# Patch embedding, two attention layers and an expert layer, pipelined over chunks

A Trainium2 kernel in raw Bass, and a series of changes to it. Each change is traced through the code, then its result is given.

The batch of 32 is cut into `NCH` = 8 chunks of `G` = 4 items, and each chunk passes through patch embedding, two attention blocks, a router and eight experts. Every engine walks the same list `ORDER`; an entry's lag says which chunk it works on, so one iteration holds steps of several chunks at once, and `run_steps` issues only the steps that the engine owns. TensorE writes many intermediate products to the single PSUM bank `pM`, and `pm_free` makes it wait for the reader of the previous use named in `PM_BEFORE`. ScalarE and VectorE empty the banks into SBUF, Pool does element-wise SBUF work such as saving `h1` and `zz` into `h1k` and `zzk`, and SP moves data to and from DRAM. Counting semaphores, mostly compared with counts worked out from `c`, carry the ordering between engines.

## The inputs

The reference program's inputs, by name, type and shape:

~~~text
x: float32 [32, 1, 64, 1000]
cls_tok: float32 [1, 1, 64]
L0_tok_weight: float32 [1600, 64]
L0_tok_bias: float32 [64]
L0_attn_Wqk: float32 [128, 64]
L0_attn_Wv: float32 [64, 64]
L0_attn_Wpos: float32 [8, 3]
L0_attn_bpos: float32 [8]
L0_attn_Wproj: float32 [64, 64]
L0_attn_bproj: float32 [64]
L0_attn_gating: float32 [8]
L0_ffn_ln1_w: float32 [64]
L0_ffn_ln2_w: float32 [64]
L0_ffn_wq: float32 [64, 64]
L0_ffn_wk: float32 [32, 64]
L0_ffn_wv: float32 [32, 64]
L0_ffn_wo: float32 [64, 64]
L0_ffn_router_w: float32 [8, 64]
L0_ffn_w1: float32 [8, 170, 64]
L0_ffn_w2: float32 [8, 64, 170]
L0_ffn_w3: float32 [8, 170, 64]
~~~

## The kernel

This version passes the check below. Parts that the changes do not touch are left out, as marked.

~~~python
from contextlib import ExitStack
import numpy as np
import concourse.bass as bass
from concourse import mybir
B, HP, WX = 32, 64, 1000
PW, SW = 25, 12
NP = (WX - PW) // SW + 1
T = NP + 1
TP = T + 1
C = 64
G = 4
NCH = B // G
GT = G * TP
H1, D1 = 8, 8
H2, KV2, D2 = 4, 2, 16
NE, HID = 8, 170
NPAIR = NE // 2
TILES = 12
HT_ROWS = 114
BANK = 512
QK1, V1C, QKV2, ROT2, ROUT, W1C = 0, 512, 576, 704, 800, 808
NSPLIT = W1C + TILES * HT_ROWS
IDENT, FOLD, COSC, SINC, MROW, MCOL, TRI, DIST, HMASK, CEND = 0, 128, 192, 288, 384, 552, 720, 784, 1033, 1036
WPOS, BPOS, GATE, BPROJ, SEND = 0, 24, 32, 40, 104
BPATCH, CLS, LN1W, LN2W, PEND = 0, 1, 2, 3, 4
WPROJ, WOUT, W3C, FEND = 0, 128, 256, 256 + TILES * HT_ROWS
LN_EPS, RMS_EPS = 1e-5, 1e-6
MAGIC = 1597463007.0
ORDER = (
    ("queries", 0, 0), ("queries", 0, 1), ("values1", 0), ("queries", 0, 2), ("queries", 0, 3),
    ("tile", 3, 6), ("position", 0),
    ("s1", 0, 0, 0), ("s1", 0, 0, 1), ("proj2a", 2), ("tile", 3, 7), ("mt1", 0, 0), ("proj2b", 2),
    ("s1", 0, 1, 0), ("st1", 0, 0, 0), ("s1", 0, 1, 1), ("st1", 0, 0, 1),
    ("patch", -1, 0), ("rms", 2), ("patch", -1, 1), ("patch", -1, 2), ("mt1", 0, 1), ("av1", 0, 0),
    ("s1", 0, 2, 0), ("st1", 0, 1, 0), ("s1", 0, 2, 1), ("st1", 0, 1, 1),
    ("patch", -1, 3), ("patch", -1, 4), ("gelu", -1), ("tile", 3, 8), ("mt1", 0, 2), ("av1", 0, 1), ("tokens", -1),
    ("xt3", 2),
    ("s1", 0, 3, 0), ("st1", 0, 2, 0), ("s1", 0, 3, 1), ("st1", 0, 2, 1),
    ("logits", 2), ("tile", 3, 9), ("mt1", 0, 3), ("av1", 0, 2), ("ln1", -1),
    ("st1", 0, 3, 0), ("st1", 0, 3, 1), ("tile", 3, 10), ("av1", 0, 3),
    ("router", 2), ("tile", 3, 11), ("xt1", -1), ("sum", 3),
    ("rst", 1), ("yt1", 0), ("v2", 1), ("keep_sum", 2), ("keep_h1", 1), ("fwt", 2, 0), ("fwt", 2, 1),
    ("s2", 1, 0), ("proj1a", 0), ("mt2", 1, 0), ("proj1b", 0),
    ("s2", 1, 1), ("st2", 1, 0), ("tile", 2, 0), ("ln2", 0), ("mt2", 1, 1), ("av2", 1, 0),
    ("s2", 1, 2), ("st2", 1, 1), ("tile", 2, 1), ("fwt", 2, 2), ("mt2", 1, 2), ("av2", 1, 1), ("xt2", 0),
    ("s2", 1, 3), ("st2", 1, 2), ("tile", 2, 2), ("p2a", 0), ("mt2", 1, 3), ("av2", 1, 2), ("p2b", 0),
    ("st2", 1, 3), ("tile", 2, 3), ("av2", 1, 3), ("rope", 0), ("fwt", 2, 3),
    ("tile", 2, 4), ("yt2", 1), ("tile", 2, 5),
)
FIRST = min(lag for _, lag, *_ in ORDER)
LOOP_FROM = max(lag for _, lag, *_ in ORDER)
LOOP_TO, LAST = NCH + FIRST, NCH + LOOP_FROM
PM_BEFORE = {
    "patch": (("proj2b", -3), ("position", -1)),
    "tokens": (("patch", 0),),
    "xt1": (("logits", -3), ("tokens", 0)),
    "values1": (("fwt3", -3), ("p2b", -1), ("xt1", 0)),
    "position": (("values1", 0),),
    "proj1a": (("fwt1", -2), ("rst", -1), ("xt1", 1)),
    "proj1b": (("proj1a", 0),),
    "xt2": (("fwt2", -2), ("proj1b", 0)),
    "p2a": (("xt2", 0),),
    "p2b": (("p2a", 0),),
    "rst": (("xt1", 2), ("logits", -1)),
    "proj2a": (("position", 2), ("fwt3", -1)),
    "proj2b": (("proj2a", 0),),
    "xt3": (("tokens", 3), ("proj2b", 0)),
    "logits": (("xt3", 0),),
    "fwt0": (("rst", 1), ("logits", 0)),
    "fwt1": (("fwt0", 0),),
    "fwt2": (("proj1b", 2), ("fwt1", 0)),
    "fwt3": (("p2b", 2), ("fwt2", 0)),
}
def exists(c):
    return not isinstance(c, int) or 0 <= c < NCH
def later(c):
    return not isinstance(c, int) or c > 0
def run_steps(i, steps):
    for step, lag, *args in ORDER:
        if step in steps and exists(i - lag):
            steps[step](i - lag, *args)
# ... lines 82 to 90 left out
def build_program(nc, x, w_patch, w_split, w_full, w2, consts, small, chan, out):
    F = mybir.dt.float32
    R = mybir.dt.float32r
    BF = mybir.dt.bfloat16
    I32 = mybir.dt.int32
    ALU = mybir.AluOpType
    ACT = mybir.ActivationFunctionType
    AX = mybir.AxisListType.X
    ctx = ExitStack()
    with ctx:
        def sb(name, shape, dt=F):
            return ctx.enter_context(nc.sbuf_tensor(name, shape, dt))
        def sem(name):
            return ctx.enter_context(nc.semaphore(name))
# ... lines 105 to 112 left out
        ch = sb("ch", [128, PEND])
        identb = sb("identb", [128, 128], BF)
        maskb = sb("maskb", [128, 2, 2 * TP], BF)
        ident = cs[:, IDENT:IDENT + 128]
        fold = cs[:, FOLD:FOLD + C]
        pos_a = sb("pos_a", [T, H1, T])
        pos_b = sb("pos_b", [T, H1, T])
        pos_s = sb("pos_s", [T, 6, H1])
        pos_t = sb("pos_t", [128, H1, T])
        one_g, pos_sum = pos_s[:, 4], pos_s[:, 5]
        xs = sb("xs", [128, 2, WX])
        emb = sb("emb", [128, 2, T])
        res = sb("res", [T, G, C])
        resb = sb("resb", [T, G, C])
        xt1 = sb("xt1", [128, G, TP], R)
        def norm_tiles(name, n):
            return dict(bst=sb(name + "_bst", [T, G, 6]), bsum=sb(name + "_bsum", [T, G, 4]),
                        mv=sb(name + "_mv", [T, G, 2]), v=sb(name + "_v", [T, n]), y=sb(name + "_y", [T, n]),
                        a=sb(name + "_a", [T, n]), b=sb(name + "_b", [T, n]), yn=sb(name + "_yn", [T, G, C]),
                        ysp=sb(name + "_ysp", [T, G, 2, C], R))
        n1, n2, n3 = norm_tiles("ln1", G), norm_tiles("ln2", 2 * G), norm_tiles("rms", G)
        hi = sb("hi", [128, 4, GT], R)
        qk1 = sb("qk1", [128, 4, GT], R)
        qm1 = sb("qm1", [128, 2, TP], R)
        v1 = sb("v1", [128, G, H1, 32])
        pv = sb("pv", [T, H1, G, D1])
        nm1 = sb("nm1", [T, 8])
        mx1 = sb("mx1", [T, 2, 128], R)
        ex1 = sb("ex1", [128, 2, 2, 4 * TP])
        avt1 = sb("avt1", [128, G, 2 * TP])
        den1 = sb("den1", [T, 4, G, H1])
        y2a = sb("y2a", [T, G, C])
        yta = sb("yta", [128, 2, TP])
        h1 = sb("h1", [T, G, C])
        zz = sb("zz", [T, G, C])
        xt2 = sb("xt2", [128, G, TP], R)
        rp1 = sb("rp1", [T, G, 96])
        rp2 = sb("rp2", [T, G, 96])
        rp = sb("rp", [T, G, 96])
        rph = sb("rph", [T, G, 96], R)
        rs = sb("rs", [T, G, 6, 64], R)
        v2n = sb("v2n", [T, G, KV2, D2])
        qk2 = sb("qk2", [128, 3, GT], R)
        qm2 = sb("qm2", [128, 2, TP], R)
        v2 = sb("v2", [128, G, KV2, 32])
        nm2 = sb("nm2", [T, 4])
        mx2 = sb("mx2", [T, 2, 128], R)
        ex2 = sb("ex2", [128, 2, 2, 2 * TP])
        avt2 = sb("avt2", [128, G, TP])
        den2 = sb("den2", [T, G, H2])
        y2b = sb("y2b", [T, G, C])
        ytb = sb("ytb", [128, 2, TP])
        h1k = sb("h1k", [T, G, C])
        zzk = sb("zzk", [T, G, C])
        zero = sb("zero", [T, 1, 1])
        x1 = sb("x1", [T, G, C])
        sq = sb("sq", [T, G, C])
        rr = sb("rr", [T, G, C])
        xt3 = sb("xt3", [128, G, TP], R)
        rt = sb("rt", [T, 8, G, NE])
        cmp1 = sb("cmp1", [T, G, NE, NE])
        cmp2 = sb("cmp2", [T, G, NE, NE])
        rsm = sb("rsm", [T, 4, G])
        fw = sb("fw", [T, G, NE, C])
        xte = sb("xte", [128, G, TP], R)
        fwt = sb("fwt", [128, NPAIR, G, TP])
        th = sb("th", [HT_ROWS, GT])
        gb = sb("gb", [HT_ROWS, 2, GT])
        hid = sb("hid", [HT_ROWS, 4, GT])
        yd = sb("yd", [128, GT])
        ot = sb("ot", [T, G, C])
        pM = ctx.enter_context(nc.psum_tensor("pM", [128, BANK], F))
        pS = ctx.enter_context(nc.psum_tensor("pS", [128, 2, BANK], F))
        pT = ctx.enter_context(nc.psum_tensor("pT", [128, 2, BANK], F))
        pG = ctx.enter_context(nc.psum_tensor("pG", [128, BANK], F))
        pU = ctx.enter_context(nc.psum_tensor("pU", [128, BANK], F))
        pY = ctx.enter_context(nc.psum_tensor("pY", [128, BANK], F))
# ... lines 190 to 198 left out
        resb_done = sem("resb_done")
        for n, name, steps in ((n1, "ln1", 15), (n2, "ln2", 15), (n3, "rms", 12)):
            n.update(stat=sem(name + "_stat"), per=steps, yn_done=sem(name + "_yn_done"),
                     yh_done=sem(name + "_yh_done"), ysp_done=sem(name + "_ysp_done"),
# ... lines 203 to 207 left out
        def attention_semaphores(a):
            return {name: sem(f"{name}{a}") for name in
                    ("s_ps", "nm_done", "mh_done", "mx_done", "mt_ps", "qm_done", "st_ps", "ex_done", "av_ps",
                     "avt_done")}
# ... lines 212 to 239 left out
        RT, MIX = 13, 7
        def bc(ap, shape):
            return ap.broadcast_to(shape)
        block = ctx.enter_context(nc.Block())
        @block.sync
        def _(sp):
            def load_images(c):
                src = x[bass.ds(c * G, G), 0].rearrange("(q b) h t -> (b h) q t", b=2)
                sp.dma_start(xs[:, :, :], src).then_inc(ld_x, 16)
            def patch(c, part):
                if part == 0 and later(c):
                    sp.wait_ge(patch_ps, c)
                    load_images(c)
            def store(c):
                sp.wait_ge(ot_done, c + 1)
                sp.dma_start(out[bass.ds(c * G, G)].rearrange("b t d -> t b d"), ot[:, :, :]).then_inc(stored, 16)
# ... lines 256 to 260 left out
            sp.dma_start(ws[:, :], w_split).then_inc(ld_w[4], 16)
            sp.dma_start(wf[:, :], w_full).then_inc(ld_w[5], 16)
            sp.dma_start(w2s[:, :, :], w2).then_inc(ld_w[6], 16)
            pipeline(sp, {"patch": patch, "sum": store})
            sp.wait_ge(stored, 16 * NCH)
        @block.tensor
        def _(pe):
            def mm(o, l, r, start=True, stop=True):
                return nc.tensor.matmul(o, l, r, start=start, stop=stop)
            def split_mm(o, cols, r):
                mm(o, wh[:, cols], r, stop=False)
                return mm(o, wl[:, cols], r, start=False)
            def split_mm_t(o, stacked, cols):
                mm(o, stacked, wh[:, cols], stop=False)
                return mm(o, stacked, wl[:, cols], start=False)
            pm_readers = {
                "values1": (v1_done, 1, 1), "position": (pv_done, 1, 1), "patch": (emb_done, 1, 1),
                "tokens": (res_done, 1, 1), "xt1": (n1["xt_done"], 1, 1), "proj1a": (yta_done, 1, 1),
                "proj1b": (h1_done, 1, 1), "xt2": (n2["xt_done"], 1, 1), "p2a": (v2n_done, 1, 1),
                "p2b": (rpb_done, 1, 1), "rst": (rst_done, 3, 3), "proj2a": (ytb_done, 1, 1),
                "proj2b": (x1_done, 1, 1), "xt3": (n3["xt_done"], 1, 1), "logits": (rt_dve, RT, 2),
                "fwt0": (fwt_done, 4, 1), "fwt1": (fwt_done, 4, 2), "fwt2": (fwt_done, 4, 3),
                "fwt3": (fwt_done, 4, 4),
            }
            def pm_free(use, c):
                for before, other in PM_BEFORE[use]:
                    if exists(c + other):
                        signal, per, n = pm_readers[before]
                        pe.wait_ge(signal, (c + other) * per + n)
                        return
            def patch(c, part):
                if part == 0:
                    if isinstance(c, int) and c == 0:
                        pe.wait_ge(ld_w[0], 16)
                    pe.wait_ge(ld_x, 16 * c + 16)
                    pm_free("patch", c)
                for j in range(5 * part, 5 * part + 5):
# ... lines 298 to 300 left out
            def tokens(c):
                pe.wait_ge(emb_done, c + 1)
                for q in range(2):
                    last = nc.tensor.transpose(pM[0:T, q * 128:q * 128 + 128], emb[:, q, :], ident)
                last.then_inc(tok_ps, 1)
# ... lines 306 to 315 left out
            def queries(c, t):
                pe.wait_ge(n1["xt_done"], c + 1)
                if t < 2:
                    if not isinstance(c, int) or c > 1:
# ... lines 320 to 327 left out
                split_mm(quads[t][:, 0:GT], slice(QK1 + t * 128, QK1 + t * 128 + 128),
                         xt1[:, :, :].rearrange("p b t -> p (b t)")).then_inc(qk1_ps, 1)
            def values1(c):
                pm_free("values1", c)
                for b in range(G):
                    last = split_mm_t(pM[0:T, b * C:b * C + C], xt1[:, b, 0:T], slice(V1C, V1C + C))
                last.then_inc(v1_ps, 1)
            def position(c):
                pm_free("position", c)
                pe.wait_ge(v1_done, c + 1)
                for h in range(H1):
                    last = mm(pM[0:T, h * 32:h * 32 + 32], pos_t[:, h, :], v1[:, :, h, 0:D1])
                last.then_inc(pv_ps, 1)
            def s1(c, b, half):
                if half == 0:
                    if b == 0:
# ... lines 344 to 353 left out
                last.then_inc(a1["s_ps"] if half else s1_half, 1)
            def st1(c, b, half):
                if half == 0:
                    pe.wait_ge(a1["qm_done"], c * G + b + 1)
# ... lines 358 to 367 left out
            def maxima_t(a, mx):
                def step(c, b):
                    pe.wait_ge(a["mx_done"], c * G + b + 1)
                    for t in range(2):
                        last = nc.tensor.transpose(pS[:, 0, t * TP:t * TP + T], mx[:, t].bitcast(F), ident[0:T, 0:T])
                    last.then_inc(a["mt_ps"], 1)
                return step
            def av1(c, b):
                pe.wait_ge(a1["ex_done"], c * G + b + 1)
                for t in range(2):
                    for j in range(4):
                        at = (j // 2 * 2 + t) * TP
                        last = mm(pT[32 * j:32 * j + 32, 0, t * TP:t * TP + TP], v1[:, b, 4 * t + j, :],
                                  ex1[:, b % 2, j % 2, at:at + TP])
                last.then_inc(a1["av_ps"], 1)
            def yt1(c):
                pe.wait_ge(a1["avt_done"], c * G + G)
                for b in range(G):
                    for t in range(2):
                        at = (b % 2) * 256 + t * 128
                        last = nc.tensor.transpose(pS[0:T, b // 2, at:at + 128], avt1[:, b, t * TP:t * TP + T], ident)
                last.then_inc(yt1_ps, 1)
            def projection(name, y_done, y, yt_ps, yt, yt_done, pr_ps, w):
                def to_rows(c):
                    pm_free(name + "a", c)
                    pe.wait_ge(y_done, c + 1)
                    for q in range(2):
                        last = nc.tensor.transpose(pM[:, q * TP:q * TP + T],
                                                   y[:, 2 * q:2 * q + 2].rearrange("p b c -> p (b c)"), ident[0:T, 0:T])
                    last.then_inc(yt_ps, 1)
                def project(c):
                    pe.wait_ge(yt_done, c + 1)
                    if isinstance(c, int) and c == 0:
                        pe.wait_ge(ld_w[5], 16)
                    for q in range(2):
                        last = mm(pM[0:T, q * 128:q * 128 + 128], yt[:, q, 0:T], wf[:, w:w + 128])
                    last.then_inc(pr_ps, 1)
                return to_rows, project
            proj1a, proj1b = projection("proj1", y2a_done, y2a, yta_ps, yta, yta_done, pra_ps, WPROJ)
            proj2a, proj2b = projection("proj2", y2b_done, y2b, ytb_ps, ytb, ytb_done, prb_ps, WOUT)
            def p2a(c):
                pe.wait_ge(n2["xt_done"], c + 1)
                pm_free("p2a", c)
                for b in range(G):
                    last = split_mm_t(pM[0:T, b * 128:b * 128 + 128], xt2[:, b, 0:T], slice(QKV2, QKV2 + 128))
                last.then_inc(p2a_ps, 1)
            def p2b(c):
                pm_free("p2b", c)
                for b in range(G):
                    last = split_mm_t(pM[0:T, b * 96:b * 96 + 96], xt2[:, b, 0:T], slice(ROT2, ROT2 + 96))
                last.then_inc(p2b_ps, 1)
            def rst(c):
                pe.wait_ge(rs_act, c + 1)
                pe.wait_ge(rs_pool, c + 1)
                if exists(c + 1):
                    pe.wait_ge(a1["avt_done"], (c + 1) * G + G)
                else:
                    pe.wait_ge(a2["avt_done"], c * G)
                for t, o in enumerate((quads[2], quads[3], pM)):
                    if t == 2:
                        pm_free("rst", c)
                    for b in range(G):
                        last = nc.tensor.transpose(o[:, b * TP:b * TP + T],
                                                   rs[:, b, 2 * t:2 * t + 2].rearrange("p a c -> p (a c)").bitcast(F),
                                                   ident[0:T, 0:T])
                    last.then_inc(rst_ps, 1)
            def s2(c, b):
                if b == 0:
                    pe.wait_ge(rst_done, c * 3 + 3)
# ... lines 437 to 451 left out
                last.then_inc(a2["s_ps"], 1)
            def st2(c, b):
                pe.wait_ge(a2["qm_done"], c * G + b + 1)
                if b > 0:
# ... lines 456 to 465 left out
                last.then_inc(a2["st_ps"], 1)
            def av2(c, b):
                pe.wait_ge(a2["ex_done"], c * G + b + 1)
                if b == 0:
                    pe.wait_ge(v2_done, c + 1)
                for h in range(H2):
                    i, t = h // 2, h % 2
                    last = mm(pT[32 * h:32 * h + 32, 0, 0:TP], v2[:, b, i, :], ex2[:, b % 2, i, t * TP:t * TP + TP])
                last.then_inc(a2["av_ps"], 1)
            def yt2(c):
                pe.wait_ge(a2["avt_done"], c * G + G)
                for b in range(G):
                    last = nc.tensor.transpose(pS[0:T, 0, b * 128:b * 128 + 128], avt2[:, b, 0:T], ident)
                last.then_inc(yt2_ps, 1)
            def logits(c):
                pe.wait_ge(n3["xt_done"], c + 1)
                for b in range(G):
                    last = split_mm_t(pM[0:T, b * NE:b * NE + NE], xt3[:, b, 0:T], slice(ROUT, ROUT + NE))
                last.then_inc(lg_ps, 1)
            def fwt_step(c, p):
                pm_free(f"fwt{p}", c)
                pe.wait_ge(fw_done, c + 1)
                for b in range(G):
                    last = nc.tensor.transpose(pM[:, b * TP:b * TP + T],
                                               fw[:, b, 2 * p:2 * p + 2].rearrange("p e c -> p (e c)"), ident[0:T, 0:T])
                last.then_inc(fwt_ps, 1)
            def down(c, k, last_pair):
# ... lines 493 to 499 left out
                last.then_inc(down_done, 1)
            def tile(c, k):
                if k == 0:
                    pe.wait_ge(kept, c + 1)
# ... lines 504 to 515 left out
                mm(pU[0:HT_ROWS, 0:GT], wf[:, W3C + k * HT_ROWS:W3C + k * HT_ROWS + HT_ROWS],
                   fwt[:, k // 3].rearrange("p b t -> p (b t)")).then_inc(u_ps, 1)
                if k >= 2 and k % 2 == 0:
                    down(c, k - 2, False)
            def expert_sum(c):
                down(c, TILES - 2, True)
                pe.wait_ge(yd_done, c + 1)
                for b in range(G):
                    last = mm(pG[0:T, b * C:b * C + C], yd[:, b * TP:b * TP + T], fold)
                last.then_inc(o_ps, 1)
# ... lines 526 to 530 left out
            def start():
                pe.wait_ge(w_low_done, 3)
                pe.wait_ge(pos_act, 3)
# ... lines 534 to 542 left out
        def _(act):
            def copy(o, i):
                return nc.scalar.activation(o, i, ACT.Copy)
            def gelu(c):
                act.wait_ge(patch_ps, c + 1)
                nc.scalar.activation(emb[:, :, 1:T], pM[:, 0:2 * NP].rearrange("p (q n) -> p q n", q=2), ACT.Gelu,
                                     bias=ch[:, BPATCH:BPATCH + 1]).then_inc(emb_done, 1)
            def highs(n):
                def step(c):
                    act.wait_ge(n["yn_done"], c + 1)
                    copy(n["ysp"][:, :, 0], n["yn"][:, :, :]).then_inc(n["yh_done"], 1)
                return step
            def stacked(n, dst):
                def step(c):
                    act.wait_ge(n["xt_ps"], c + 1)
                    if dst is xt3 and later(c):
                        act.wait_ge(kept, c)
                    copy(dst[:, :, 0:T],
                         pM[:, 0:GT].rearrange("p (b t) -> p b t", b=G)[:, :, 0:T]).then_inc(n["xt_done"], 1)
                return step
            def queries(c, t):
                act.wait_ge(qk1_ps, c * 4 + t + 1)
                nc.scalar.activation(hi[:, t], quads[t][:, 0:GT], ACT.Identity,
                                     bias=cs[:, HMASK + 2:HMASK + 3] if t >= 2 else 0.0).then_inc(hi_done, 1)
            def position(c):
                act.wait_ge(pv_ps, c + 1)
                copy(pv[:, :, :, :].rearrange("p h b d -> p (h b d)"), pM[0:T, 0:G * C]).then_inc(pv_done, 1)
            def exps(a, ex, width, scale, c, b):
                act.wait_ge(a["st_ps"], c * G + b + 1)
                if b >= 2 or later(c):
                    act.wait_ge(a["av_ps"], c * G + b - 1)
                nc.scalar.activation(ex[0:T, b % 2, :, 0:width], pT[0:T, :, 0:width], ACT.Exp,
                                     scale=scale).then_inc(a["ex_done"], 1)
            def exps1(c, b, half):
                if half == 1:
                    exps(a1, ex1, 4 * TP, D1 ** -0.5, c, b)
            def exps2(c, b):
                exps(a2, ex2, 2 * TP, D2 ** -0.5, c, b)
            def values(a, avt, width):
                def step(c, b):
                    act.wait_ge(a["av_ps"], c * G + b + 1)
                    copy(avt[:, b, 0:width], pT[:, 0, 0:width]).then_inc(a["avt_done"], 1)
                return step
            def mixed(ps, yt, done):
                def step(c):
                    act.wait_ge(ps, c + 1)
                    copy(yt[:, :, 0:T], pM[:, 0:2 * TP].rearrange("p (q t) -> p q t", q=2)[:, :, 0:T]).then_inc(done, 1)
                return step
            def p2a(c):
                act.wait_ge(rpa_done, c + 1)
                copy(v2n[:, :, :, :], pM[0:T].rearrange("p (b n) -> p b n", b=G)[:, :, 96:128]
                     .rearrange("p b (k d) -> p b k d", k=KV2)).then_inc(v2n_done, 1)
            def rope(c):
                act.wait_ge(rp_done, c + 1)
                if later(c):
                    act.wait_ge(rst_ps, c * 3)
                heads = rp[:, :, :].rearrange("p b (h d) -> p b h d", d=D2)
                copy(rph[:, :, :], rp[:, :, :]).then_inc(rph_done, 1)
                copy(rs[:, :, :, 0:16], heads)
                copy(rs[:, :, 0:4, 32:48], heads[:, :, 0:4])
                copy(rs[:, :, 4:6, 16:32], heads[:, :, 4:6]).then_inc(rs_act, 1)
            def v2_step(c):
                act.wait_ge(v2n_done, c + 1)
                copy(v2[0:T, :, :, 0:D2], v2n[:, :, :, :]).then_inc(v2_done, 1)
            def rst(c):
                for t, o in enumerate((quads[2], quads[3], pM)):
                    act.wait_ge(rst_ps, c * 3 + t + 1)
                    copy(qk2[:, t].rearrange("p (b t) -> p b t", b=G)[:, :, 0:T],
                         o[:, 0:GT].rearrange("p (b t) -> p b t", b=G)[:, :, 0:T]).then_inc(rst_done, 1)
            def router(c):
                act.wait_ge(rt_dve, c * RT + 2)
                nc.scalar.activation(rt[:, 1], rt[:, 0], ACT.Exp).then_inc(rt_exp, 1)
            def fwt_step(c, p):
                act.wait_ge(fwt_ps, c * 4 + p + 1)
                copy(fwt[:, p, :, 0:T],
                     pM[:, 0:GT].rearrange("p (b t) -> p b t", b=G)[:, :, 0:T]).then_inc(fwt_done, 1)
            def tile(c, k):
                act.wait_ge(g_ps, c * TILES + k + 1)
                if k > 0 or later(c):
                    act.wait_ge(gb_done, c * TILES + k)
                nc.scalar.activation(th[:, :], pG[0:HT_ROWS, 0:GT], ACT.Tanh, scale=0.5).then_inc(th_done, 1)
            def expert_sum(c):
                act.wait_ge(down_done, c * 6 + 6)
                copy(yd[:, :], pY[:, 0:GT]).then_inc(yd_done, 1)
            act.wait_ge(ld_w[2], 16)
            nc.scalar.activation(pos_s[:, 3], sm[0:T, GATE:GATE + H1], ACT.Exp, scale=-1.0).then_inc(pos_act, 1)
            act.wait_ge(pos_pool, 7)
            nc.scalar.activation(pos_a[:, :, :], pos_b[:, :, :], ACT.Exp).then_inc(pos_act, 1)
            act.wait_ge(pos_pe, 1)
            act.wait_ge(zeroed, 1)
            act.wait_ge(ld_w[1], 16)
            act.wait_ge(ld_w[3], 16)
            copy(pos_t[0:T, :, :].rearrange("p (a h) t -> p a h t", a=2),
                 pS[0:T, :, 0:4 * T].rearrange("p a (h t) -> p a h t", h=4)).then_inc(pos_act, 1)
# ... lines 637 to 644 left out
        def _(dve):
            V = nc.vector
# ... lines 647 to 672 left out
            def center(dst, src, mv, rstd):
                for b in range(G):
                    last = V.tensor_scalar(dst[:, b, :], src[:, b, :], mv[:, b, 0:1], rstd[:, b:b + 1],
                                           ALU.subtract, ALU.mult)
                return last
            def tokens(c):
                dve.wait_ge(tok_ps, c + 1)
                if later(c):
                    dve.wait_ge(resb_done, c)
                V.tensor_copy(res[:, :, :].rearrange("p b c -> p (b c)"), pM[0:T, 0:G * C]).then_inc(res_done, 1)
            def ln1(c):
                dve.wait_ge(res_done, c + 1)
                moments(n1, c, res)
                V.tensor_scalar(n1["v"][:, :], n1["mv"][:, :, 1], LN_EPS, None, ALU.add).then_inc(n1["stat"], 1)
                dve.wait_ge(n1["stat"], c * n1["per"] + 5)
                rsqrt(n1, c * n1["per"] + 5)
                center(n1["yn"], res, n1["mv"], n1["y"]).then_inc(n1["yn_done"], 1)
            def queries(c, t):
                dve.wait_ge(hi_done, c * 4 + t + 1)
                V.scalar_tensor_tensor(qk1[:, t], hi[:, t].bitcast(F), cs[:, HMASK + t // 2:HMASK + t // 2 + 1],
                                       quads[t][:, 0:GT], ALU.mult, ALU.add).then_inc(qk1_done, 1)
            def values1(c):
                dve.wait_ge(v1_ps, c + 1)
                V.tensor_copy(v1[0:T, :, :, 0:D1],
                              pM[0:T, 0:G * C].rearrange("p (b h d) -> p b h d", b=G, h=H1)).then_inc(v1_done, 1)
            def maxima(a, c, b, nm, scores, heads_hi, heads_lo):
                dve.wait_ge(a["s_ps"], c * G + b + 1)
                V.tensor_reduce(nm[:, :], scores, AX, ALU.max, negate=True).then_inc(a["nm_done"], 1)
                dve.wait_ge(a["nm_done"], c * G + b + 1)
                V.tensor_copy(heads_hi, nm[:, :].rearrange("p (a b t) -> p a b t", a=2, t=2)).then_inc(a["mh_done"], 1)
                dve.wait_ge(a["mh_done"], c * G + b + 1)
                V.tensor_tensor(heads_lo, nm[:, :].rearrange("p (a b t) -> p a b t", a=2, t=2),
                                heads_hi.bitcast(F), ALU.subtract).then_inc(a["mx_done"], 1)
            m1 = mx1[:, :, :].rearrange("p t (j2 bk r) -> p bk j2 t r", j2=2, bk=2)
            m2 = mx2[:, :, :].rearrange("p t (a i r) -> p i a t r", i=2, a=1)
            def s1(c, b, half):
                if half == 1:
                    maxima(a1, c, b, nm1, pS[0:T, :, 0:4 * TP].rearrange("p a (s t) -> p a s t", t=TP)[:, :, :, 0:T],
                           m1[:, :, :, :, 24], m1[:, :, :, :, 25])
            def s2(c, b):
                maxima(a2, c, b, nm2, pS[0:T, :, 0:2 * TP].rearrange("p a (s t) -> p a s t", t=TP)[:, :, :, 0:T],
                       m2[:, :, :, :, 48], m2[:, :, :, :, 49])
            def shifted(a, qm, qk):
                def step(c, b):
                    dve.wait_ge(a["mt_ps"], c * G + b + 1)
                    if b > 0 or later(c):
                        dve.wait_ge(a["st_ps"], c * G + b)
                    V.tensor_tensor(qm[:, :, 0:T], pS[:, 0, 0:2 * TP].rearrange("p (a t) -> p a t", a=2)[:, :, 0:T],
                                    qk[:, 0:2, b * TP:b * TP + T].bitcast(F), ALU.add).then_inc(a["qm_done"], 1)
                return step
            def yt1(c):
# ... lines 724 to 744 left out
                V.tensor_tensor(y2h, y2h, bc(s[2].rearrange("p b (h d) -> p b h d", d=1), [T, G, H1, D1]),
                                ALU.mult).then_inc(y2a_done, 1)
            def proj1b(c):
                dve.wait_ge(pra_ps, c + 1)
                dve.wait_ge(resb_done, c + 1)
                if later(c):
                    dve.wait_ge(h1_kept, c)
                V.tensor_tensor(h1[:, :, :].rearrange("p b c -> p (b c)"), pM[0:T, 0:G * C],
                                resb[:, :, :].rearrange("p b c -> p (b c)"), ALU.add).then_inc(h1_done, 1)
            def ln2(c):
                dve.wait_ge(h1_done, c + 1)
                moments(n2, c, h1)
                mv, v = n2["mv"], n2["v"]
                V.tensor_scalar(v[:, 0:G], mv[:, :, 1], LN_EPS, None, ALU.add)
                V.tensor_scalar(v[:, G:2 * G], mv[:, :, 1], 1.0 + RMS_EPS, RMS_EPS * LN_EPS, ALU.mult,
                                ALU.add).then_inc(n2["stat"], 1)
                dve.wait_ge(n2["stat"], c * n2["per"] + 5)
                rsqrt(n2, c * n2["per"] + 5)
                center(n2["yn"], h1, mv, n2["y"][:, G:2 * G]).then_inc(n2["yn_done"], 1)
                center(zz, h1, mv, n2["y"][:, 0:G]).then_inc(zz_done, 1)
            def rotate(ps, width, tab, dst, done):
                def step(c):
                    dve.wait_ge(ps, c + 1)
                    V.tensor_tensor(dst[:, :, :], pM[0:T, 0:G * width].rearrange("p (b n) -> p b n", b=G)[:, :, 0:96],
                                    bc(cs[0:T, tab:tab + 96].rearrange("p (a n) -> p a n", a=1), [T, G, 96]),
                                    ALU.mult).then_inc(done, 1)
                return step
# ... lines 772 to 779 left out
            def proj2b(c):
                dve.wait_ge(prb_ps, c + 1)
                dve.wait_ge(h1_kept, c + 1)
                V.tensor_tensor(x1[:, :, :].rearrange("p b c -> p (b c)"), pM[0:T, 0:G * C],
                                zzk[:, :, :].rearrange("p b c -> p (b c)"), ALU.add).then_inc(x1_done, 1)
# ... lines 785 to 795 left out
            def one(ap):
                return ap.rearrange("p (b e) -> p b e", e=1)
            def logits(c):
                lg = pM[0:T, 0:G * NE].rearrange("p (b e) -> p b e", b=G)
                dve.wait_ge(lg_ps, c + 1)
                V.tensor_reduce(rsm[:, 0], lg, AX, ALU.max).then_inc(rt_dve, 1)
                dve.wait_ge(rt_dve, c * RT + 1)
                V.tensor_tensor(rt[:, 0], lg, bc(one(rsm[:, 0]), [T, G, NE]), ALU.subtract).then_inc(rt_dve, 1)
            def router(c):
                k = c * RT
                dve.wait_ge(rt_exp, c + 1)
# ... lines 807 to 835 left out
                V.tensor_tensor(rt[:, 5], rt[:, 4], bc(one(rsm[:, 1]), [T, G, NE]), ALU.mult).then_inc(wt_done, 1)
            def tile(c, k):
                dve.wait_ge(th_done, c * TILES + k + 1)
                V.scalar_tensor_tensor(gb[:, k % 2, :], th[:, :], 1.0, pG[0:HT_ROWS, 0:GT], ALU.add,
# ... lines 840 to 845 left out
            def expert_sum(c):
                dve.wait_ge(o_ps, c + 1)
                dve.wait_ge(rr_done, c + 1)
                if later(c):
                    dve.wait_ge(stored, 16 * c)
                V.tensor_tensor(ot[:, :, :].rearrange("p b c -> p (b c)"), pG[0:T, 0:G * C],
                                rr[:, :, :].rearrange("p b c -> p (b c)"), ALU.add).then_inc(ot_done, 1)
# ... lines 853 to 897 left out
            def start():
                dve.wait_ge(ld_w[5], 16)
                dve.wait_ge(ld_w[6], 16)
                V.tensor_scalar(w2s[:, :, :].rearrange("p k c -> p (k c)"), w2s[:, :, :].rearrange("p k c -> p (k c)"),
                                0.5, None, ALU.mult).then_inc(w_half_done, 1)
                V.tensor_scalar(wf[:, W3C:FEND], wf[:, W3C:FEND], ch[:, LN2W:LN2W + 1], None,
                                ALU.mult).then_inc(w_half_done, 1)
# ... lines 905 to 911 left out
        def _(pool):
            P = nc.gpsimd
            def lows(n):
                def step(c):
                    pool.wait_ge(n["yh_done"], c + 1)
                    P.tensor_tensor(n["ysp"][:, :, 1], n["yn"][:, :, :], n["ysp"][:, :, 0].bitcast(F),
                                    ALU.subtract).then_inc(n["ysp_done"], 1)
                return step
            def residual(c):
                pool.wait_ge(res_done, c + 1)
                if later(c):
                    pool.wait_ge(h1_done, c)
                P.tensor_tensor(resb[:, :, :], res[:, :, :],
                                bc(sm[0:T, BPROJ:BPROJ + C].rearrange("p (b c) -> p b c", b=1), [T, G, C]),
                                ALU.add).then_inc(resb_done, 1)
            def rope(c):
                pool.wait_ge(rpb_done, c + 1)
                P.tensor_tensor(rp[:, :, :], rp1[:, :, :], rp2[:, :, :], ALU.add).then_inc(rp_done, 1)
                pool.wait_ge(rph_done, c + 1)
                heads = rp[:, :, :].rearrange("p b (h d) -> p b h d", d=D2)
                highs = rph[:, :, :].rearrange("p b (h d) -> p b h d", d=D2).bitcast(F)
                P.tensor_tensor(rs[:, :, 0:4, 16:32], heads[:, :, 0:4], highs[:, :, 0:4], ALU.subtract)
                P.tensor_tensor(rs[:, :, 4:6, 32:48], heads[:, :, 4:6], highs[:, :, 4:6],
                                ALU.subtract).then_inc(rs_pool, 1)
            def squares(c):
                pool.wait_ge(x1_done, c + 1)
                P.tensor_tensor(sq[:, :, :], x1[:, :, :], x1[:, :, :], ALU.mult).then_inc(sq_done, 1)
                lows(n3)(c)
            def router(c):
                pool.wait_ge(wt_done, c + 1)
                for b in range(G):
                    last = P.tensor_tensor(fw[:, b], bc(n3["yn"][:, b].rearrange("p (e c) -> p e c", e=1), [T, NE, C]),
                                           bc(rt[:, 5, b].rearrange("p (e c) -> p e c", c=1), [T, NE, C]), ALU.mult)
                last.then_inc(fw_done, 1)
            def keep_sum(c):
                if later(c):
                    pool.wait_ge(ot_done, c)
                P.tensor_tensor(rr[:, :, :], x1[:, :, :], h1k[:, :, :], ALU.add).then_inc(rr_done, 1)
                P.tensor_copy(xte[:, :, :], xt3[:, :, :].bitcast(F)).then_inc(kept, 1)
            def keep_h1(c):
                pool.wait_ge(zz_done, c + 1)
                if later(c):
                    pool.wait_ge(x1_done, c)
                    pool.wait_ge(rr_done, c)
                P.tensor_tensor(zzk[:, :, :], zz[:, :, :], bc(zero[:, :, :], [T, G, C]), ALU.add)
                P.tensor_copy(h1k[:, :, :], h1[:, :, :]).then_inc(h1_kept, 1)
            for t in (v1, v2, ex1, ex2):
                P.memset(t[:, :, :, :], 0.0)
            P.memset(zero[:, :, :], 0.0)
            P.memset(rs[:, :, :, :].bitcast(F), 0.0).then_inc(zeroed_pool, 1)
            pool.wait_ge(zeroed_pool, 1)
            P.memset(v1[0:T, :, :, D1:D1 + 1], 1.0)
            P.memset(v2[0:T, :, :, D2:D2 + 1], 1.0)
            P.memset(rs[:, :, 4:6, 48:50].bitcast(F), 1.0).then_inc(zeroed_pool, 1)
            pool.wait_ge(ld_w[1], 16)
            pool.wait_ge(ld_w[2], 16)
            wpos = sm[0:T, WPOS:WPOS + 24].rearrange("p (h k) -> p h k", k=3)
            dist = cs[0:T, DIST:DIST + 3 * T].rearrange("p (k t) -> p k t", k=3)
            n = 0
            for k in range(3):
                dst = pos_a if k == 0 else pos_b
                P.tensor_tensor(dst[:, :, :], bc(dist[:, k:k + 1], [T, H1, T]), bc(wpos[:, :, k:k + 1], [T, H1, T]),
                                ALU.mult).then_inc(pos_pool, 1)
                n += 1
                pool.wait_ge(pos_pool, n)
                if k > 0:
                    P.tensor_tensor(pos_a[:, :, :], pos_a[:, :, :], pos_b[:, :, :], ALU.add).then_inc(pos_pool, 1)
                    n += 1
                    pool.wait_ge(pos_pool, n)
            P.tensor_tensor(pos_a[:, :, :], pos_a[:, :, :],
                            bc(sm[0:T, BPOS:BPOS + H1].rearrange("p (h t) -> p h t", t=1), [T, H1, T]),
                            ALU.add).then_inc(pos_pool, 1)
            pool.wait_ge(pos_dve, 3)
            P.tensor_tensor(pos_b[:, :, :], pos_a[:, :, :],
                            bc(pos_s[:, 0].rearrange("p (h t) -> p h t", t=1), [T, H1, T]),
                            ALU.subtract).then_inc(pos_pool, 1)
            pipeline(pool, {"ln1": lows(n1), "position": residual, "ln2": lows(n2), "rope": rope, "rms": squares,
                            "router": router, "keep_sum": keep_sum, "keep_h1": keep_h1})
def _split_weights(Wqk, Wv, wq, wk, wv, router_w, w1):
    w = np.zeros((C, NSPLIT), np.float32)
# ... lines 992 to 1018 left out
def _down_weights(w2):
    d = np.zeros((NPAIR, 3 * HT_ROWS, C), np.float32)
    for e in range(NE):
        d[e // 2, e % 2 * HID:e % 2 * HID + HID] = w2[e].T
    return np.ascontiguousarray(d.reshape(TILES, HT_ROWS, C).transpose(1, 0, 2))
def _patch_weights(weight):
    w = np.zeros((128, PW, 128), np.float32)
    taps = weight.reshape(HP, PW, C)
    for n in range(2):
        w[n * C:n * C + C, :, n * C:n * C + C] = taps
    return w
def _constants():
# ... lines 1031 to 1036 left out
    k[:T, COSC:COSC + 96] = np.tile(np.concatenate([cos, cos], 1), 6)
    k[:T, SINC:SINC + 96] = np.tile(np.concatenate([-sin, sin], 1), 6)
# ... lines 1039 to 1041 left out
    k[:T, MROW:MROW + 2 * TP] = np.tile(by_row, 2)
    k[:T, MCOL:MCOL + 2 * TP] = np.tile(by_col, 2)
# ... lines 1044 to 1052 left out
def kernel(x, cls_tok, L0_tok_weight, L0_tok_bias, L0_attn_Wqk, L0_attn_Wv, L0_attn_Wpos, L0_attn_bpos,
# ... lines 1054 to 1072 left out
    args = [nc.dram_tensor(f"in_{n}", v.shape, mybir.dt.from_np(v.dtype), kind="ExternalInput").ap()
            for n, v in arrays.items()]
    out = nc.dram_tensor("out_0", (B, T, C), mybir.dt.float32, kind="ExternalOutput").ap()
# ... lines 1076 to 1079 left out
~~~

## The check

Each version is built for the chip and then run in the instruction-level simulator with its race detector on. The run must end, and the outputs must be finite and agree with the reference within bounds. A version can fail by a data race (a PSUM bank conflict among them), a semaphore race, a deadlock, NaN or inf, wrong values, a read of memory that it has not written, or a refusal by the build. The simulator fills memory that was never written with NaN and refuses most reads of bytes that still belong to an earlier tile.

## Change 1, to the kernel above

~~~diff
--- before.py
+++ after.py
@@ -32,19 +32,19 @@
     ("s1", 0, 0, 0), ("s1", 0, 0, 1), ("proj2a", 2), ("tile", 3, 7), ("mt1", 0, 0), ("proj2b", 2),
     ("s1", 0, 1, 0), ("st1", 0, 0, 0), ("s1", 0, 1, 1), ("st1", 0, 0, 1),
     ("patch", -1, 0), ("rms", 2), ("patch", -1, 1), ("patch", -1, 2), ("mt1", 0, 1), ("av1", 0, 0),
-    ("s1", 0, 2, 0), ("st1", 0, 1, 0), ("s1", 0, 2, 1), ("st1", 0, 1, 1),
+    ("s1", 0, 2, 0), ("st1", 0, 1, 0), ("s1", 0, 2, 1), ("st1", 0, 1, 1), ("rms_out", 2),
     ("patch", -1, 3), ("patch", -1, 4), ("gelu", -1), ("tile", 3, 8), ("mt1", 0, 2), ("av1", 0, 1), ("tokens", -1),
     ("xt3", 2),
-    ("s1", 0, 3, 0), ("st1", 0, 2, 0), ("s1", 0, 3, 1), ("st1", 0, 2, 1),
-    ("logits", 2), ("tile", 3, 9), ("mt1", 0, 3), ("av1", 0, 2), ("ln1", -1),
-    ("st1", 0, 3, 0), ("st1", 0, 3, 1), ("tile", 3, 10), ("av1", 0, 3),
-    ("router", 2), ("tile", 3, 11), ("xt1", -1), ("sum", 3),
+    ("s1", 0, 3, 0), ("st1", 0, 2, 0), ("s1", 0, 3, 1), ("st1", 0, 2, 1), ("ln1", -1),
+    ("logits", 2), ("tile", 3, 9), ("mt1", 0, 3), ("av1", 0, 2),
+    ("st1", 0, 3, 0), ("st1", 0, 3, 1), ("tile", 3, 10), ("ln1_out", -1), ("av1", 0, 3),
+    ("tile", 3, 11), ("router", 2), ("xt1", -1), ("sum", 3),
     ("rst", 1), ("yt1", 0), ("v2", 1), ("keep_sum", 2), ("keep_h1", 1), ("fwt", 2, 0), ("fwt", 2, 1),
     ("s2", 1, 0), ("proj1a", 0), ("mt2", 1, 0), ("proj1b", 0),
-    ("s2", 1, 1), ("st2", 1, 0), ("tile", 2, 0), ("ln2", 0), ("mt2", 1, 1), ("av2", 1, 0),
-    ("s2", 1, 2), ("st2", 1, 1), ("tile", 2, 1), ("fwt", 2, 2), ("mt2", 1, 2), ("av2", 1, 1), ("xt2", 0),
-    ("s2", 1, 3), ("st2", 1, 2), ("tile", 2, 2), ("p2a", 0), ("mt2", 1, 3), ("av2", 1, 2), ("p2b", 0),
-    ("st2", 1, 3), ("tile", 2, 3), ("av2", 1, 3), ("rope", 0), ("fwt", 2, 3),
+    ("s2", 1, 1), ("st2", 1, 0), ("ln2", 0), ("tile", 2, 0), ("mt2", 1, 1), ("av2", 1, 0),
+    ("s2", 1, 2), ("st2", 1, 1), ("tile", 2, 1), ("fwt", 2, 2), ("mt2", 1, 2), ("av2", 1, 1), ("ln2_out", 0),
+    ("s2", 1, 3), ("st2", 1, 2), ("tile", 2, 2), ("xt2", 0), ("mt2", 1, 3), ("av2", 1, 2), ("p2a", 0),
+    ("st2", 1, 3), ("tile", 2, 3), ("p2b", 0), ("av2", 1, 3), ("rope", 0), ("fwt", 2, 3),
     ("tile", 2, 4), ("yt2", 1), ("tile", 2, 5),
 )
 FIRST = min(lag for _, lag, *_ in ORDER)
~~~

The change reorders `ORDER`, moving `ln1`, `ln2`, `router`, `xt2`, `p2a` and `p2b`, and adds the entries `rms_out`, `ln1_out` and `ln2_out`. Two things are to be checked: whether every `PM_BEFORE` entry still names the step that last used `pM` in the new order, and whether the new per-engine orders leave no circular wait and tolerate names missing from an engine's `steps`.

Down the new `ORDER`, `pM` is used by `values1`, `position`, `proj2a`, `proj2b`, `patch`, `tokens`, `xt3`, `logits`, `xt1`, `rst`, `fwt` 0 and 1, `proj1a`, `proj1b`, `fwt` 2, `xt2`, `p2a`, `p2b`, `fwt` 3. `xt2`, `p2a` and `p2b` come later but stay between `fwt` 2 and `fwt` 3. `xt2` at lag 0 follows `fwt` 2 at lag 2, which is `("fwt2", -2)`; `fwt` 3 at lag 2 follows `p2b` at lag 0, which is `("p2b", 2)`. The first pair of each entry names the user directly before it, and any later pair serves the iterations in which that user does not exist.

All engines walk one list, so waits on earlier entries cannot form a circle. `ln1` needs `res_done` from `tokens`, `ln2` needs `h1_done` from `proj1b`, `p2a` needs `xt_done` from `xt2`, `p2b` needs `v2n_done` from `p2a`, and `router` needs `rt_dve` from `logits`; every producer stands earlier. `fwt` 0 needs `fw_done` and still follows `router`.

`run_steps` tests `if step in steps`, so an engine skips a name that it lacks. The new names use lags -1, 0 and 2, inside the existing -1 to 3.

Verdict: it passes the check.

Result: the version passed the check.

## Change 2, to the kernel above

~~~diff
--- before.py
+++ after.py
@@ -952,7 +952,6 @@
                 pool.wait_ge(zz_done, c + 1)
                 if later(c):
                     pool.wait_ge(x1_done, c)
-                    pool.wait_ge(rr_done, c)
                 P.tensor_tensor(zzk[:, :, :], zz[:, :, :], bc(zero[:, :, :], [T, G, C]), ALU.add)
                 P.tensor_copy(h1k[:, :, :], h1[:, :, :]).then_inc(h1_kept, 1)
             for t in (v1, v2, ex1, ex2):
~~~

The change deletes the wait on `rr_done` that `keep_h1` makes on the Pool engine for every chunk after the first. Two things are to be checked: whether the read of `h1k` by `keep_sum` for the previous chunk is ordered before the `tensor_copy` that overwrites `h1k`, and whether `x1_done` alone covers the earlier reads of `zzk` before it is rewritten.

In iteration `i` Pool runs `("keep_sum", 2)` and then `("keep_h1", 1)`, so `keep_h1` for chunk `c` directly follows `keep_sum` for chunk `c - 1`. `keep_sum` reads `h1k` in the add that raises `rr_done`; `keep_h1` overwrites it with `P.tensor_copy(h1k[:, :, :], h1[:, :, :])`. The remaining waits are `zz_done` at `c + 1`, raised by `ln2` one iteration earlier, and `x1_done` at `c`, raised by `proj2b` earlier in this iteration. Neither depends on that `keep_sum`, so from `c = 1` no wait shows that the read of `h1k` has completed when the write is issued. Place in Pool's queue is not completion, and the detector sees an unordered read and write.

By the Trainium skill's GPSIMD reference, each Q7 core finishes its share of one instruction before starting the next, and both instructions use partitions 0 to 82, so a chip would not be harmed.

`zzk` is covered: `proj2b` reads it in the instruction that raises `x1_done`, and a count of `c` means chunk `c - 1` is done. `h1k` alone races.

Verdict: it fails with a data race.

Result: the version failed with a data race.

~~~text
RaceCondition: Single-core race (core 0)
WRITE(h1k) without proper synchronization with prior op READ(h1k) which is Pool instruction #45, but this WRITE is only synchronized with Pool instructions through #39.
Prior Instruction I-5425 :  PL TensorTensor out=[dt.float32@rr_set:[[256, 83], [1, 256]]] in=[dt.float32@x1_set:[[256, 83], [1, 256]], dt.float32@h1k_set:[[256, 83], [1, 256]]] op=AluOpType.add  update:S[rr_done]++1
Current Instruction I-5430 :  PL TensorCopy out=[dt.float32@h1k_set:[[256, 83], [1, 256]]] in=[dt.float32@h1_set:[[256, 83], [1, 256]]]  update:S[h1_kept]++1
~~~

## Change 3, to the kernel above

~~~diff
--- before.py
+++ after.py
@@ -276,7 +276,7 @@
             pm_readers = {
                 "values1": (v1_done, 1, 1), "position": (pv_done, 1, 1), "patch": (emb_done, 1, 1),
                 "tokens": (res_done, 1, 1), "xt1": (n1["xt_done"], 1, 1), "proj1a": (yta_done, 1, 1),
-                "proj1b": (h1_done, 1, 1), "xt2": (n2["xt_done"], 1, 1), "p2a": (v2n_done, 1, 1),
+                "proj1b": (h1_done, 1, 1), "xt2": (n2["xt_done"], 1, 1), "p2a": (rpa_done, 1, 1),
                 "p2b": (rpb_done, 1, 1), "rst": (rst_done, 3, 3), "proj2a": (ytb_done, 1, 1),
                 "proj2b": (x1_done, 1, 1), "xt3": (n3["xt_done"], 1, 1), "logits": (rt_dve, RT, 2),
                 "fwt0": (fwt_done, 4, 1), "fwt1": (fwt_done, 4, 2), "fwt2": (fwt_done, 4, 3),
@@ -412,6 +412,8 @@
                     last = split_mm_t(pM[0:T, b * 128:b * 128 + 128], xt2[:, b, 0:T], slice(QKV2, QKV2 + 128))
                 last.then_inc(p2a_ps, 1)
             def p2b(c):
+                pe.wait_ge(v2n_done, c + 1)
+                pe.wait_ge(rpa_done, c + 1)
                 pm_free("p2b", c)
                 for b in range(G):
                     last = split_mm_t(pM[0:T, b * 96:b * 96 + 96], xt2[:, b, 0:T], slice(ROT2, ROT2 + 96))
@@ -952,7 +954,6 @@
                 pool.wait_ge(zz_done, c + 1)
                 if later(c):
                     pool.wait_ge(x1_done, c)
-                    pool.wait_ge(rr_done, c)
                 P.tensor_tensor(zzk[:, :, :], zz[:, :, :], bc(zero[:, :, :], [T, G, C]), ALU.add)
                 P.tensor_copy(h1k[:, :, :], h1[:, :, :]).then_inc(h1_kept, 1)
             for t in (v1, v2, ex1, ex2):
~~~

The change makes `rpa_done` the `pm_readers` entry for `p2a`, has `p2b` wait on `v2n_done` and `rpa_done`, and drops `keep_h1`'s wait on `rr_done`. Two things are to be checked: whether `p2b` overwrites `pM` only after both the `v2n` copy and the `rp1` multiply have read it, and whether `keep_sum` finishes reading `h1k` before `keep_h1` rewrites it.

`p2b` now waits for `v2n_done` and `rpa_done` at `c + 1`, and `pm_free("p2b", c)` follows `("p2a", 0)` to the same `rpa_done` count. ScalarE raises `v2n_done` when its copy has read `pM`; VectorE raises `rpa_done` when the multiply into `rp1` has. ScalarE's `p2a` still starts on `rpa_done`, so the two reads do not overlap either. `"p2a"` is named as a previous use in `PM_BEFORE` only under `"p2b"`, so the new reader entry weakens no other use of `pM`. This place holds.

On Pool, `keep_sum` for chunk `c - 1` reads `h1k` while forming `rr`, and the next step is `keep_h1` for chunk `c`, whose `tensor_copy` rewrites `h1k`. `rr_done` rises on completion of that read, and its wait is gone. `zz_done` comes from `ln2` one iteration back and `x1_done` from `proj2b` before `keep_sum`, so neither vouches for the read. At `c = 1` the write of `h1k` is unordered against it: a data race. A chip would be unharmed, since the Trainium skill's GPSIMD reference has each core finish its own partitions before its next instruction.

Verdict: it fails with a data race.

Result: the version failed with a data race.

~~~text
RaceCondition: Single-core race (core 0)
WRITE(h1k) without proper synchronization with prior op READ(h1k) which is Pool instruction #45, but this WRITE is only synchronized with Pool instructions through #39.
Prior Instruction I-5435 :  PL TensorTensor out=[dt.float32@rr_set:[[256, 83], [1, 256]]] in=[dt.float32@x1_set:[[256, 83], [1, 256]], dt.float32@h1k_set:[[256, 83], [1, 256]]] op=AluOpType.add  update:S[rr_done]++1
Current Instruction I-5440 :  PL TensorCopy out=[dt.float32@h1k_set:[[256, 83], [1, 256]]] in=[dt.float32@h1_set:[[256, 83], [1, 256]]]  update:S[h1_kept]++1
~~~
